# A change to a kernel

A Trainium2 kernel in raw Bass. Each change is traced through the code before it is run; then its result is given, and at the end why.

## The inputs

From the reference program:

~~~python
kernel_name = 'mk_conv_preact_d4_conv_nchw16_39d9e1'
~~~

The reference program's inputs, by name, type and shape:

~~~text
x: float32 [8, 16, 512, 512]
L0_conv_w_experts: float32 [3, 16, 16, 3, 3]
L0_conv_bias: float32 [16]
L0_conv_fc_w: float32 [3, 16]
L0_conv_fc_b: float32 [3]
L1_conv_weight: float32 [16, 16, 3, 3]
L2_conv_weight: float32 [16, 16, 3, 3]
L3_conv_filter_w: float32 [16, 16, 5]
~~~

## The kernel

This version passes the check below. Parts that the changes do not touch are left out, as marked.

~~~python
import concourse.bass as bass
from concourse import mybir
from contextlib import ExitStack
N_IMG, C, H, W = 8, 16, 512, 512
P = 128
ROWS = P // C
BLOCKS = 4
UNITS = H // (ROWS * BLOCKS)
Q = 32
LAYERS = 4
PAD = 2
WP = W + 2 * PAD
SLOTS = 4
HALF = BLOCKS // 2
TAPS = 3
EXPERTS = 3
GROUP_EPS = 1e-5
SPLIT_SCALE = 64.0
SQUARE_COLS = 3 * TAPS * Q
DIAGONAL_COLS = 2 * TAPS * Q
OUTER, INNER = (0, 3), (1, 2)
SQUARE_PIECES = [(0, -1, 1, 0), (0, 0, 3, C), (1, 5, 3, 0), (1, 8, 1, 3 * C)]
DIAGONAL_PIECES = [(0, 0, -1), (0, 1, 0), (0, 2, 1), (0, 3, 2), (1, 0, 1), (1, 1, 2), (1, 2, 3), (1, 3, 4)]
def build(nc, x, experts, bands, averages, small, out):
    fp32, fp16 = mybir.dt.float32, mybir.dt.float16
    ALU, ACT, AX = mybir.AluOpType, mybir.ActivationFunctionType, mybir.AxisListType
    EXTRA = [0, 1, 1, 0]
    STEPS = [2 * UNITS + n for n in EXTRA]
    W_COLS = [SQUARE_COLS, SQUARE_COLS, SQUARE_COLS, DIAGONAL_COLS]
    DMA = 16
    ctx = ExitStack()
    with ctx:
        def sb(name, shape, dt):
            return ctx.enter_context(nc.sbuf_tensor(name, shape, dt))
        def sem(name):
            return ctx.enter_context(nc.semaphore(name))
        image = sb("image", [P, UNITS, BLOCKS, W], fp32)
        split = sb("split", [P, SLOTS, BLOCKS, 2, WP], fp16)
        windows = sb("windows", [P, 2, BLOCKS, 4, WP], fp16)
        normed = sb("normed", [P, 2, HALF, W], fp32)
# ... lines 41 to 49 left out
        mean = sb("mean", [P, 1], fp32)
# ... lines 51 to 56 left out
        scale = sb("scale", [P, 1], fp32)
        shift = sb("shift", [P, 1], fp32)
# ... lines 59 to 64 left out
        psum = ctx.enter_context(nc.psum_tensor("psum", [P, 2, BLOCKS, W], fp32))
        fc_w, fc_b, bias = tiny[:, 0:EXPERTS], tiny[:, EXPERTS:2 * EXPERTS], tiny[:, 2 * EXPERTS:2 * EXPERTS + 1]
        mean_ps, var_ps, logit_ps = psum[:, 0, 0, 0:1], psum[:, 0, 1, 0:1], psum[:, 0, 2, 0:EXPERTS]
        stage = image[:, UNITS - 1, :, :].rearrange("p b w -> p (b w)")
        x_in = [sem(f"x_in{k}") for k in range(4)]
        x_out = [sem(f"x_out{k}") for k in range(4)]
        windows_in = [sem(f"windows_in{k}") for k in range(4)]
        row0_in = sem("row0_in")
        consts_in = sem("consts_in")
        bands_in = sem("bands_in")
        fixed_high = sem("fixed_high")
        fixed_low = sem("fixed_low")
        filled = sem("filled")
        high_done = sem("high_done")
        low_done = sem("low_done")
        split_done = sem("split_done")
# ... lines 81 to 87 left out
        var_done = sem("var_done")
        var_eps_done = sem("var_eps_done")
        root_done = sem("root_done")
        scalars_done = sem("scalars_done")
        zed_done = sem("zed_done")
        logit_done = sem("logit_done")
        top_done = sem("top_done")
# ... lines 95 to 98 left out
        dve_step = sem("dve_step")
        block = ctx.enter_context(nc.Block())
        def halves(img, layer, i, k, h):
            return img * (2 * LAYERS * UNITS) + i * 8 + (2 * layer * UNITS + 2 * k + h)
        def step_in_layer(layer, i, k, h):
            first_unit = isinstance(i, int) and i == 0 and k == 0
            return 2 * k + h + (0 if first_unit else EXTRA[layer])
        def step(img, layer, i, k, h):
            return img * sum(STEPS) + i * 8 + (sum(STEPS[:layer]) + step_in_layer(layer, i, k, h) + 1)
        def edge_step(img, layer):
            return img * sum(STEPS) + (sum(STEPS[:layer]) + 3)
        def window_dmas(layer, k):
            pieces, split_ones = (16 // 2, 2) if layer < 3 else (len(DIAGONAL_PIECES), 1)
            return pieces + (split_ones if k in (0, 3) else 0)
        def windows_level(img, layer, i, k):
            in_image = sum(4 * window_dmas(l, k) for l in range(LAYERS))
            before = sum(4 * window_dmas(l, k) for l in range(layer))
            return img * (DMA * in_image) + i * (DMA * window_dmas(layer, k)) + DMA * (before + window_dmas(layer, k))
        def x_level(img, i):
            return img * (4 * BLOCKS * DMA) + (i * (BLOCKS * DMA) + BLOCKS * DMA)
        def dram_rows(t, img, i, k, b):
            v = t[bass.ds(img, 1)].rearrange("o c (i k b r) w -> (o r) c i k b w", k=4, b=BLOCKS, r=ROWS)
            return v[:, :, bass.ds(i, 1), k, b, :]
        def image_block(i, k, b):
            return image[:, :, :, :].rearrange("p (i k) b w -> p i k b w", k=4)[:, bass.ds(i, 1), k, b, :]
        def image_half(i, k, h, n=HALF):
            v = image[:, :, :, :].rearrange("p u b w -> p (u b) w")
            return v[:, bass.ds(i * (4 * BLOCKS) + (k * BLOCKS + h * HALF), n), :]
        @block.sync
        def _(sp):
            def load_unit(img, i, k):
                for b in range(BLOCKS):
                    sp.dma_start(image_block(i, k, b), dram_rows(x, img, i, k, b)).then_inc(x_in[k], DMA)
            def store_unit(img, i, k):
                for b in range(BLOCKS):
                    sp.dma_start(dram_rows(out, img, i, k, b), image_block(i, k, b)).then_inc(x_out[k], DMA)
            def runs(t, first, n, start, step_size, count, length):
                a = t[first:first + n]
                return bass.AP(a.tensor, a.offset + start, [[a.ap[0][0], n], [step_size, count], [1, length]])
            def sources(layer, u, k, side, first, row):
                at = lambda slot, b: (slot % SLOTS * BLOCKS + b) * (2 * WP)
                if side == 0:
                    return [(0, BLOCKS, split, first, at(k, 0))]
                if side < 0:
                    inside = (1, BLOCKS - 1, split, first, at(k, 0))
                    if k > 0:
                        return [(0, BLOCKS, split, first, at(k, 0) - 2 * WP)]
                    if u > 0:
                        return [(0, 1, split, first, at(SLOTS - 1, BLOCKS - 1)), inside]
                    if layer == 0:
                        return [(0, 1, split, C, at(k, 0)), inside]
                    return [(0, 1, wrap, 7 * C if layer < 3 else Q, 0), inside]
                inside = (0, BLOCKS - 1, split, first, at(k, 1))
                if k < 3:
                    return [(0, BLOCKS, split, first, at(k, 1))]
                if u < UNITS - 1:
                    return [inside, (BLOCKS - 1, 1, split, first, at(0, 0))]
                if layer == 0:
                    return [inside, (BLOCKS - 1, 1, split, 6 * C, at(k, BLOCKS - 1))]
                return [inside, (BLOCKS - 1, 1, wrap, 0 if layer < 3 else Q, 0)]
            def fetch_windows(layer, u, k):
                n_dmas, slot = 0, k % 2 * BLOCKS * 4 * WP
                if layer < 3:
                    for window, row, n_rows, into in SQUARE_PIECES:
                        side = row // ROWS
                        for part in range(2):
                            for b, n, t, first, at in sources(layer, u, k, side, row % ROWS * C, row):
                                sp.dma_start(runs(windows, into + part * 4 * C, n_rows * C, slot + (b * 4 + window) * WP, 4 * WP, n, WP),
                                             runs(t, first, n_rows * C, at + part * WP, 2 * WP, n, WP)).then_inc(windows_in[k], DMA)
                                n_dmas += 1
                else:
                    for window, g, quadrant in DIAGONAL_PIECES:
                        skew = 2 * (g - 1) - 3
                        c0 = max(0, -PAD - skew)
                        c1 = min(WP, W + PAD - skew)
                        for b, n, t, first, at in sources(layer, u, k, quadrant // 4, quadrant % 4 * Q, None):
                            sp.dma_start(runs(windows, g * Q, Q, slot + (b * 4 + window * 2) * WP + c0, 4 * WP, n, WP + c1 - c0),
                                         runs(t, first, Q, at + c0 + skew + PAD, 2 * WP, n, WP + c1 - c0)).then_inc(windows_in[k], DMA)
                            n_dmas += 1
                assert n_dmas == window_dmas(layer, k)
            def windows_step(img, layer, i, k, u):
                if u >= 2:
                    level = sp.to_reg(halves(img, layer, i, k - 1, 0))
                    sp.wait_ge(bands_in, DMA)
                    sp.wait_ge(conv_done, level)
                level = sp.to_reg(step(img, layer, i, k + 1, 0) if u < UNITS - 1 else step(img, layer, i, k, 1))
                sp.wait_ge(bands_in, DMA)
                sp.wait_ge(split_done, level)
                fetch_windows(layer, u, k)
            def store_step(img, i, k):
                level = sp.to_reg(halves(img, 3, i, k, 2))
                sp.wait_ge(bands_in, DMA)
                sp.wait_ge(y_done, level)
                store_unit(img, i, k)
            def reload_step(img, i, k):
                with sp.If(img < N_IMG - 1):
                    level = sp.to_reg(x_level(img, i))
                    sp.wait_ge(bands_in, DMA)
                    sp.wait_ge(x_out[k], level)
                    level = sp.to_reg(x_level(img, i + 3))
                    sp.wait_ge(bands_in, DMA)
                    sp.wait_ge(x_in[k], level)
                    load_unit(nc.s_assert_within(img + 1, 1, N_IMG - 1, skip_runtime_bounds_check_because="only images before the last come here"), i, k)
            sp.dma_start(stage[:, 0:sum(W_COLS[1:])], bands).then_inc(bands_in, DMA)
            for u in range(UNITS):
                i, k = divmod(u, 4)
                if u >= 4:
                    sp.wait_ge(x_in[k], x_level(0, i - 1))
                if u == UNITS - 1:
                    sp.wait_ge(fixed_low, 3)
                load_unit(0, i, k)
                if u == 3:
                    sp.dma_start(group_avg[:, :], averages).then_inc(consts_in, DMA)
                    sp.dma_start(tiny[:, :], small).then_inc(consts_in, DMA)
                    sp.dma_start(expert_w[:, :, :], experts).then_inc(consts_in, DMA)
            sp.wait_ge(filled, 1)
            with sp.Fori(0, N_IMG) as img:
                for layer in range(3):
                    windows_step(img, layer, 0, 0, 0)
                    if layer > 0:
                        sp.dma_start(wrap[0:C, :, :], split[0:C, 0, 0, :, :]).then_inc(row0_in, DMA)
                        level = sp.to_reg(img * (2 * DMA) + layer * DMA)
                        sp.wait_ge(bands_in, DMA)
                        sp.wait_ge(row0_in, level)
                    for u in range(1, 4):
# ... lines 224 to 229 left out
                for u in range(4):
                    windows_step(img, 3, 0, u, u)
                    if u >= 2:
                        store_step(img, 0, u - 2)
                    if u >= 3:
                        reload_step(img, 0, u - 3)
                with sp.Fori(1, 3) as i:
                    for k in range(4):
                        windows_step(img, 3, i, k, 4 + k)
                        store_step(img, *((i, k - 2) if k >= 2 else (i - 1, k + 2)))
                        reload_step(img, *((i, k - 3) if k >= 3 else (i - 1, k + 1)))
                for u in range(12, UNITS + 2):
                    if u < UNITS:
                        windows_step(img, 3, 3, u % 4, u)
                    store_step(img, *divmod(u - 2, 4))
                    reload_step(img, *divmod(u - 3, 4))
                reload_step(img, *divmod(UNITS - 1, 4))
            for k in range(4):
                sp.wait_ge(x_out[k], x_level(N_IMG - 1, 3))
        @block.gpsimd
        def _(pool):
            def pad_columns(layer, t):
                def col(w, n=1):
                    return t[..., PAD + w:PAD + w + n] if len(t.shape) == 3 else t[:, :, :, PAD + w:PAD + w + n]
                if layer == 3:
                    nc.gpsimd.memset(col(-2, 2), 0.0)
                    return nc.gpsimd.memset(col(W, 2), 0.0)
                left, right = (1, W - 2) if layer == 0 else (W - 1, 0)
                nc.gpsimd.tensor_copy(col(-1), col(left))
                return nc.gpsimd.tensor_copy(col(W), col(right))
            def pad_half(img, layer, i, k, h):
                level = pool.to_reg(step(img, layer, i, k, h))
                pool.wait_ge(filled, 1)
                pool.wait_ge(low_done, level)
                pad_columns(layer, split[:, k, HALF * h:HALF * h + HALF, :, :]).then_inc(split_done, 1)
            nc.gpsimd.memset(wrap[:, :, :], 0.0)
            nc.gpsimd.memset(windows[:, :, :, :, :], 0.0)
            for col in (0, WP - PAD):
                nc.gpsimd.memset(split[:, :, :, :, col:col + PAD], 0.0)
            nc.gpsimd.memset(ones[:, :], 1.0)
            nc.gpsimd.memset(minus_half[:, :], -0.5).then_inc(filled, 1)
            pool.wait_ge(filled, 1)
            with pool.Fori(0, N_IMG) as img:
                for layer in range(LAYERS):
                    pool.wait_ge(var_eps_done, img * LAYERS + layer + 1)
                    nc.gpsimd.tensor_tensor(root[:, :], var_eps[:, :], minus_half[:, :], ALU.pow).then_inc(root_done, 1)
                    for h in range(2):
                        pad_half(img, layer, 0, 0, h)
                    if EXTRA[layer]:
                        level = pool.to_reg(edge_step(img, layer))
                        pool.wait_ge(filled, 1)
                        pool.wait_ge(low_done, level)
                        pad_columns(layer, wrap[:, :, :]).then_inc(split_done, 1)
                    for k in range(1, 4):
                        for h in range(2):
                            pad_half(img, layer, 0, k, h)
                    with pool.Fori(1, 4) as i:
                        for k in range(4):
                            for h in range(2):
                                pad_half(img, layer, i, k, h)
        @block.scalar
        def _(act):
            def normalize(into, source, partitions=slice(0, P)):
                return nc.scalar.activation(into, source, ACT.Identity, bias=shift[partitions, :], scale=scale[partitions, :])
            def high_half(img, layer, i, k, h):
                n = step_in_layer(layer, i, k, h)
                if not (isinstance(i, int) and i == 0 and n < 2):
                    act.wait_ge(low_done, step(img, layer, i, k, h) - 2)
                source = image_half(i, k, h)
                normalize(normed[:, n % 2, :, :], source)
                normalize(split[:, k, HALF * h:HALF * h + HALF, 0, PAD:PAD + W], source).then_inc(high_done, 1)
            def high_unit(img, layer, i, k, wait_slot):
                if wait_slot:
                    act.wait_ge(conv_done, halves(img, layer, i - 1, k, 2))
                    act.wait_ge(windows_in[(k + 1) % 4], windows_level(img, layer, i - 1 if k < 3 else i, (k + 1) % 4))
                for h in range(2):
                    high_half(img, layer, i, k, h)
                if layer == 0:
                    level = act.to_reg(step(img, layer, i, k, 1))
                    act.wait_ge(bands_in, DMA)
                    act.wait_ge(high_done, level)
                    whole = image_half(i, k, 0, BLOCKS)
                    nc.scalar.activation(whole, whole, ACT.Identity, bias=bias, scale=1.0).then_inc(bias_done, 1)
            act.wait_ge(bands_in, DMA)
            at = 0
            for layer in (1, 2, 3):
                nc.scalar.activation(weights[layer][:, 0, :], stage[:, at:at + W_COLS[layer]], ACT.Copy,
                                     scale=SPLIT_SCALE).then_inc(fixed_high, 1)
                at += W_COLS[layer]
            with act.Fori(0, N_IMG) as img:
                for layer in range(LAYERS):
                    act.wait_ge(scalars_done, img * LAYERS + layer + 1)
                    for k in range(4):
                        high_unit(img, layer, 0, k, False)
                        if layer == 0 and k == 0:
                            act.wait_ge(top_done, img + 1)
                            nc.scalar.activation(expd[:, :], logits[:, :], ACT.Exp, bias=top[:, 1:2], scale=1.0,
                                                 accum_out=total[:, 0:1]).then_inc(exp_done, 1)
                            act.wait_ge(mixed_done, img + 1)
                            nc.scalar.copy(weights[0][:, 0, :], mixed_w[:, :]).then_inc(mix_high, 1)
                        if EXTRA[layer] and k == 0:
                            edge = slice(3 * Q, 4 * Q)
                            source = image[edge, UNITS - 1, BLOCKS - 1, :]
                            act.wait_ge(low_done, edge_step(img, layer) - 2)
                            normalize(normed[edge, 0, 0, :], source, edge)
                            normalize(wrap[edge, 0, PAD:PAD + W], source, edge).then_inc(high_done, 1)
                    with act.Fori(1, 4) as i:
                        for k in range(4):
                            high_unit(img, layer, i, k, True)
        @block.vector
        def _(dve):
            SMALL_STEPS = 4 * LAYERS + 6
            def low_half(img, layer, i, k, h):
                n = step_in_layer(layer, i, k, h) % 2
                dve.wait_ge(high_done, step(img, layer, i, k, h))
                nc.vector.tensor_tensor(split[:, k, HALF * h:HALF * h + HALF, 1, PAD:PAD + W], normed[:, n, :, :],
                                        split[:, k, HALF * h:HALF * h + HALF, 0, PAD:PAD + W],
                                        ALU.subtract).then_inc(low_done, 1)
            def low_unit(img, layer, i, k):
                low_half(img, layer, i, k, 0)
                low_half(img, layer, i, k, 1)
            def statistics(i, k, h):
                v = stats[:, :, :, :].rearrange("p u b s -> p (u b) s")
                for b in range(HALF):
                    block_no = i * (4 * BLOCKS) + (k * BLOCKS + h * HALF + b)
                    last = nc.vector.bn_stats(v[:, bass.ds(block_no, 1), :].rearrange("p o s -> p (o s)"),
                                              image[:, :, :, :].rearrange("p u b w -> p (u b) w")[:, bass.ds(block_no, 1), :].rearrange("p o w -> p (o w)"))
                last.then_inc(stats_done, 1)
            def output_unit(img, layer, i, k):
                for h in range(2):
                    dve.wait_ge(conv_done, halves(img, layer, i, k, h + 1))
                    if layer == 0:
                        dve.wait_ge(bias_done, img * UNITS + i * 4 + (k + 1))
                    x_half = image_half(i, k, h)
                    nc.vector.scalar_tensor_tensor(x_half, psum[:, k % 2, HALF * h:HALF * h + HALF, :], 1.0 / SPLIT_SCALE ** 2,
                                                   x_half, ALU.mult, ALU.add).then_inc(y_done, 1)
                    if layer < 3:
                        dve.wait_ge(y_done, halves(img, layer, i, k, h + 1))
                        statistics(i, k, h)
            def next_statistics(img, i, k):
                with dve.If(img < N_IMG - 1):
                    dve.wait_ge(x_in[k], x_level(img, i + 4))
                    statistics(i, k, 0)
                    statistics(i, k, 1)
            at = 0
            for layer in (1, 2, 3):
                dve.wait_ge(fixed_high, layer)
                nc.vector.scalar_tensor_tensor(weights[layer][:, 1, :], stage[:, at:at + W_COLS[layer]], SPLIT_SCALE,
                                               weights[layer][:, 0, :], ALU.mult, ALU.subtract).then_inc(fixed_low, 1)
                at += W_COLS[layer]
            for u in range(UNITS):
                i, k = divmod(u, 4)
                dve.wait_ge(x_in[k], x_level(0, i))
                statistics(i, k, 0)
                statistics(i, k, 1)
            dve.wait_ge(consts_in, 3 * DMA)
            with dve.Fori(0, N_IMG) as img:
                done = [0]
                def small(instruction):
                    done[0] += 1
                    instruction.then_inc(dve_step, 1)
                    dve.wait_ge(dve_step, img * SMALL_STEPS + done[0])
                for layer in range(LAYERS):
                    level = dve.to_reg(halves(img, layer, 4, 0, 0))
                    dve.wait_ge(consts_in, 3 * DMA)
                    dve.wait_ge(stats_done, level)
                    nc.vector.bn_aggr(agg[:, :], stats[:, :, :, :].rearrange("p u b s -> p (u b s)")).then_inc(agg_done, 1)
                    dve.wait_ge(mean_done, img * LAYERS + layer + 1)
                    nc.vector.tensor_copy(mean[:, :], mean_ps)
                    small(nc.vector.tensor_tensor(dev[:, :], agg[:, 0:1], mean_ps, ALU.subtract))
                    nc.vector.scalar_tensor_tensor(var_p[:, :], dev[:, :], dev[:, :], agg[:, 1:2],
                                                   ALU.mult, ALU.add).then_inc(var_p_done, 1)
                    dve.wait_ge(var_done, img * LAYERS + layer + 1)
                    nc.vector.tensor_scalar(var_eps[:, :], var_ps, GROUP_EPS, None, ALU.add).then_inc(var_eps_done, 1)
                    dve.wait_ge(root_done, img * LAYERS + layer + 1)
                    small(nc.vector.scalar_tensor_tensor(newton[:, 0:1], root[:, :], var_eps[:, :], root[:, :],
                                                         ALU.mult, ALU.mult))
                    small(nc.vector.tensor_scalar(newton[:, 1:2], newton[:, 0:1], -0.5, 1.5, ALU.mult, ALU.add))
                    small(nc.vector.scalar_tensor_tensor(scale[:, :], root[:, :], SPLIT_SCALE, newton[:, 1:2],
                                                         ALU.mult, ALU.mult))
                    nc.vector.scalar_tensor_tensor(shift[:, :], mean[:, :], -1.0, scale[:, :],
                                                   ALU.mult, ALU.mult).then_inc(scalars_done, 1)
                    if layer == 0:
                        nc.vector.tensor_scalar(zed[:, :], fc_w, dev[:, :], scale[:, :], ALU.mult, ALU.mult).then_inc(zed_done, 1)
                        dve.wait_ge(logit_done, img + 1)
                        small(nc.vector.scalar_tensor_tensor(logits[:, :], logit_ps, 1.0 / (SPLIT_SCALE * ROWS), fc_b,
                                                             ALU.mult, ALU.add))
                        small(nc.vector.reduce_max(top[:, 0:1], logits[:, :], AX.X))
                        nc.vector.tensor_scalar(top[:, 1:2], top[:, 0:1], -1.0, None, ALU.mult).then_inc(top_done, 1)
                        low_unit(img, layer, 0, 0)
                        dve.wait_ge(exp_done, img + 1)
                        small(nc.vector.reciprocal(total[:, 1:2], total[:, 0:1]))
                        small(nc.vector.tensor_scalar(routing[:, :], expd[:, :], total[:, 1:2], SPLIT_SCALE, ALU.mult, ALU.mult))
# ... lines 423 to 425 left out
                        nc.vector.scalar_tensor_tensor(mixed_w[:, :], expert_w[:, 2, :], routing[:, 2:3], mixed_w[:, :],
                                                       ALU.mult, ALU.add).then_inc(mixed_done, 1)
                        dve.wait_ge(mix_high, img + 1)
                        nc.vector.tensor_tensor(weights[0][:, 1, :], mixed_w[:, :], weights[0][:, 0, :],
                                                ALU.subtract).then_inc(mix_low, 1)
                    else:
                        low_unit(img, layer, 0, 0)
                        if EXTRA[layer]:
                            edge = slice(3 * Q, 4 * Q)
                            dve.wait_ge(high_done, edge_step(img, layer))
                            nc.vector.tensor_tensor(wrap[edge, 1, PAD:PAD + W], normed[edge, 0, 0, :],
                                                    wrap[edge, 0, PAD:PAD + W], ALU.subtract).then_inc(low_done, 1)
                    low_unit(img, layer, 0, 1)
                    low_unit(img, layer, 0, 2)
                    def four_units(i, first):
                        for k in range(4):
                            low_unit(img, layer, *((i, 3) if k == 0 else (i + 1, k - 1)))
                            output_unit(img, layer, i, k)
                            if layer == 3 and (k >= 2 or not first):
                                next_statistics(img, *((i, k - 2) if k >= 2 else (i - 1, k + 2)))
                    four_units(0, True)
                    with dve.Fori(1, 3) as i:
                        four_units(i, False)
                    for k in range(4):
                        if k == 0:
                            low_unit(img, layer, 3, 3)
                        output_unit(img, layer, 3, k)
                        if layer == 3:
                            next_statistics(img, *divmod(12 + k - 2, 4))
                    if layer == 3:
                        next_statistics(img, 3, 2)
                        next_statistics(img, 3, 3)
                assert done[0] == SMALL_STEPS
        @block.tensor
        def _(pe):
            PRODUCTS = ((0, 0), (0, 1), (1, 0))
            def inner_products(layer, k, b, q):
                w = weights[layer][:, :, :].rearrange("p s (m t n) -> p s m t n", m=3, n=Q)
                return [(w[:, w_part, q, t, :], split[:, k, b, x_part, PAD + t - 1:PAD + t - 1 + W])
                        for t in range(TAPS) for w_part, x_part in PRODUCTS]
            def outer_products(layer, k, b, q):
                w = weights[layer][:, :, :].rearrange("p s (m t n) -> p s m t n", m=3, n=Q)
                return [(w[:, w_part, 0, t, :], windows[:, k % 2, b, OUTER.index(q), PAD + t - 1:PAD + t - 1 + W])
                        for t in range(TAPS) for w_part in range(2)]
            def diagonal_products(k, b, q):
                w = weights[3][:, :, :].rearrange("p s (m t n) -> p s m t n", m=2, n=Q)
                first = 3 - 2 * (q % 2)
                return [(w[:, w_part, q % 2, t, :], windows[:, k % 2, b, q // 2 * 2 + x_part, first + t - 1:first + t - 1 + W])
                        for t in range(TAPS) for w_part, x_part in PRODUCTS]
# ... lines 475 to 482 left out
            def conv_unit(img, layer, i, k):
                first_unit = isinstance(i, int) and i == 0 and k == 0
                for h in range(2):
                    if not (isinstance(i, int) and i == 0 and k < 2):
                        pe.wait_ge(y_done, halves(img, layer, i, k - 2, h + 1))
                    if first_unit and layer < 3:
                        pe.wait_ge(split_done, step(img, layer, i, k, h))
                        for b in range(HALF * h, HALF * h + HALF):
                            multiply(k, b, {q: inner_products(layer, k, b, q) for q in INNER})
                if not first_unit and layer < 3:
                    pe.wait_ge(split_done, step(img, layer, i, k, 1))
                pe.wait_ge(windows_in[k], windows_level(img, layer, i, k))
                for h in range(2):
                    for b in range(HALF * h, HALF * h + HALF):
                        if layer == 3:
                            products = {q: diagonal_products(k, b, q) for q in range(4)}
                        else:
                            products = {q: outer_products(layer, k, b, q) for q in OUTER}
                            if not first_unit:
                                products.update({q: inner_products(layer, k, b, q) for q in INNER})
                        last = multiply(k, b, products)
                    last.then_inc(conv_done, 1)
            pe.wait_ge(filled, 1)
            pe.wait_ge(consts_in, 3 * DMA)
            pe.wait_ge(fixed_low, 3)
            with pe.Fori(0, N_IMG) as img:
                for layer in range(LAYERS):
                    pe.wait_ge(agg_done, img * LAYERS + layer + 1)
                    nc.tensor.matmul(mean_ps, group_avg[:, :], agg[:, 0:1], start=True, stop=True).then_inc(mean_done, 1)
                    pe.wait_ge(var_p_done, img * LAYERS + layer + 1)
                    nc.tensor.matmul(var_ps, group_avg[:, :], var_p[:, :], start=True, stop=True).then_inc(var_done, 1)
                    if layer == 0:
                        pe.wait_ge(zed_done, img + 1)
                        nc.tensor.matmul(logit_ps, ones[:, :], zed[:, :], start=True, stop=True).then_inc(logit_done, 1)
                        pe.wait_ge(mix_low, img + 1)
                    pe.wait_ge(scalars_done, img * LAYERS + layer + 1)
                    for k in range(4):
                        conv_unit(img, layer, 0, k)
                    with pe.Fori(1, 4) as i:
                        for k in range(4):
                            conv_unit(img, layer, i, k)
def lay_out(L0_conv_w_experts, L0_conv_bias, L0_conv_fc_w, L0_conv_fc_b, L1_conv_weight, L2_conv_weight, L3_conv_filter_w):
    import numpy as np
    def window(w):
        m = np.zeros((2, 4, C, TAPS, 2, C), np.float32)
        for out_row in range(2):
            for kh in range(3):
                m[:, out_row + kh, :, :, out_row, :] = w[:, :, kh, :].transpose(1, 2, 0)
        return m.reshape(P, TAPS * Q)
    def inner(w, q):
        m = np.zeros((ROWS, C, TAPS, 2, C), np.float32)
        for out_row in range(2):
            for kh in range(3):
                m[2 * q + out_row + kh - 1, :, :, out_row, :] = w[:, :, kh, :].transpose(1, 2, 0)
        return m.reshape(P, TAPS * Q)
    def square(w):
        return np.concatenate([window(w)] + [inner(w, q) for q in INNER], axis=1)
    def diagonal(f):
        m = np.zeros((4, 2, C, 2, TAPS, 2, C), np.float32)
        for g in range(4):
            for row in range(2):
                for place in range(2):
                    for out_row in range(2):
                        tap = 2 * (g - 1 - place) + row - out_row
                        if -2 <= tap <= 2:
                            m[g, row, :, place, row - out_row + 1, out_row, :] = f[:, :, tap + 2].T
        return m.reshape(P, DIAGONAL_COLS)
    experts = np.stack([square(w) for w in L0_conv_w_experts], axis=1)
    bands = np.concatenate([square(L1_conv_weight[:, :, ::-1, ::-1]), square(L2_conv_weight[:, :, ::-1, ::-1]),
                            diagonal(L3_conv_filter_w)], axis=1)
    partition = np.arange(P)
    group = (partition % C) // 2
    group_avg = np.where(group[:, None] == group[None, :], np.float32(1.0 / (P // (C // 2))), np.float32(0.0))
    small = np.zeros((P, 2 * EXPERTS + 1), np.float32)
    for r in range(ROWS):
        small[C * r:C * r + C, 0:EXPERTS] = L0_conv_fc_w.T
        small[C * r:C * r + C, EXPERTS:2 * EXPERTS] = L0_conv_fc_b
        small[C * r:C * r + C, 2 * EXPERTS] = L0_conv_bias
    return np.ascontiguousarray(experts), np.ascontiguousarray(bands), group_avg, small
def kernel(x, L0_conv_w_experts, L0_conv_bias, L0_conv_fc_w, L0_conv_fc_b, L1_conv_weight, L2_conv_weight, L3_conv_filter_w):
# ... lines 563 to 566 left out
                                       L1_conv_weight, L2_conv_weight, L3_conv_filter_w)]
    experts, bands, group_avg, small = lay_out(*weights)
    arrays = {"x": np.ascontiguousarray(x), "experts": experts, "bands": bands, "group_avg": group_avg, "small": small}
    nc = bacc.Bacc("TRN2", target_bir_lowering=False, num_devices=1, dynamic_dma_scratch_size=1024)
    aps = [nc.dram_tensor(n, a.shape, mybir.dt.from_np(a.dtype), kind="ExternalInput").ap() for n, a in arrays.items()]
    out = nc.dram_tensor("out", (N_IMG, C, H, W), mybir.dt.float32, kind="ExternalOutput").ap()
    build(nc, *aps, out)
# ... lines 574 to 576 left out
~~~

## The check

Each version is built for the chip and then run in the instruction-level simulator with its race detector on. The run must end, and the outputs must be finite and agree with the reference within bounds. A version can fail by a data race, a semaphore race, a deadlock, NaN or inf, wrong values, a read of memory that it has not written, or a refusal by the build. The simulator fills memory that was never written with NaN and refuses most reads of bytes that still belong to an earlier tile.

## Change 1, to the kernel above

~~~diff
--- before.py
+++ after.py
@@ -10,10 +10,12 @@
 LAYERS = 4
 PAD = 2
 WP = W + 2 * PAD
+EARLY = 2
 SLOTS = 4
 HALF = BLOCKS // 2
 TAPS = 3
 EXPERTS = 3
+SCRATCH = 4096
 GROUP_EPS = 1e-5
 SPLIT_SCALE = 64.0
 SQUARE_COLS = 3 * TAPS * Q
@@ -27,6 +29,7 @@
     EXTRA = [0, 1, 1, 0]
     STEPS = [2 * UNITS + n for n in EXTRA]
     W_COLS = [SQUARE_COLS, SQUARE_COLS, SQUARE_COLS, DIAGONAL_COLS]
+    SMALL_STEPS = (5 + 2 * EARLY) * LAYERS + 6 + sum(EXTRA)
     DMA = 16
     ctx = ExitStack()
     with ctx:
@@ -88,7 +91,6 @@
         var_done = sem("var_done")
         var_eps_done = sem("var_eps_done")
         root_done = sem("root_done")
-        scalars_done = sem("scalars_done")
         zed_done = sem("zed_done")
         logit_done = sem("logit_done")
         top_done = sem("top_done")
@@ -107,6 +109,8 @@
             return img * sum(STEPS) + i * 8 + (sum(STEPS[:layer]) + step_in_layer(layer, i, k, h) + 1)
         def edge_step(img, layer):
             return img * sum(STEPS) + (sum(STEPS[:layer]) + 3)
+        def scalars_step(layer):
+            return sum(5 + 2 * EARLY + EXTRA[l] + (6 if l == 0 else 0) for l in range(layer)) + 5
         def window_dmas(layer, k):
             pieces, split_ones = (16 // 2, 2) if layer < 3 else (len(DIAGONAL_PIECES), 1)
             return pieces + (split_ones if k in (0, 3) else 0)
@@ -126,16 +130,13 @@
             return v[:, bass.ds(i * (4 * BLOCKS) + (k * BLOCKS + h * HALF), n), :]
         @block.sync
         def _(sp):
-            def load_unit(img, i, k):
-                for b in range(BLOCKS):
-                    sp.dma_start(image_block(i, k, b), dram_rows(x, img, i, k, b)).then_inc(x_in[k], DMA)
             def store_unit(img, i, k):
                 for b in range(BLOCKS):
                     sp.dma_start(dram_rows(out, img, i, k, b), image_block(i, k, b)).then_inc(x_out[k], DMA)
             def runs(t, first, n, start, step_size, count, length):
                 a = t[first:first + n]
                 return bass.AP(a.tensor, a.offset + start, [[a.ap[0][0], n], [step_size, count], [1, length]])
-            def sources(layer, u, k, side, first, row):
+            def sources(layer, u, k, side, first):
                 at = lambda slot, b: (slot % SLOTS * BLOCKS + b) * (2 * WP)
                 if side == 0:
                     return [(0, BLOCKS, split, first, at(k, 0))]
@@ -156,49 +157,54 @@
                 if layer == 0:
                     return [inside, (BLOCKS - 1, 1, split, 6 * C, at(k, BLOCKS - 1))]
                 return [inside, (BLOCKS - 1, 1, wrap, 0 if layer < 3 else Q, 0)]
-            def fetch_windows(layer, u, k):
+            def fetch_windows(layer, u, k, side):
                 n_dmas, slot = 0, k % 2 * BLOCKS * 4 * WP
                 if layer < 3:
                     for window, row, n_rows, into in SQUARE_PIECES:
-                        side = row // ROWS
+                        if row // ROWS != side:
+                            continue
                         for part in range(2):
-                            for b, n, t, first, at in sources(layer, u, k, side, row % ROWS * C, row):
+                            for b, n, t, first, at in sources(layer, u, k, side, row % ROWS * C):
                                 sp.dma_start(runs(windows, into + part * 4 * C, n_rows * C, slot + (b * 4 + window) * WP, 4 * WP, n, WP),
                                              runs(t, first, n_rows * C, at + part * WP, 2 * WP, n, WP)).then_inc(windows_in[k], DMA)
                                 n_dmas += 1
                 else:
                     for window, g, quadrant in DIAGONAL_PIECES:
+                        if quadrant // 4 != side:
+                            continue
                         skew = 2 * (g - 1) - 3
                         c0 = max(0, -PAD - skew)
                         c1 = min(WP, W + PAD - skew)
-                        for b, n, t, first, at in sources(layer, u, k, quadrant // 4, quadrant % 4 * Q, None):
+                        for b, n, t, first, at in sources(layer, u, k, side, quadrant % 4 * Q):
                             sp.dma_start(runs(windows, g * Q, Q, slot + (b * 4 + window * 2) * WP + c0, 4 * WP, n, WP + c1 - c0),
                                          runs(t, first, Q, at + c0 + skew + PAD, 2 * WP, n, WP + c1 - c0)).then_inc(windows_in[k], DMA)
                             n_dmas += 1
-                assert n_dmas == window_dmas(layer, k)
+                return n_dmas
             def windows_step(img, layer, i, k, u):
                 if u >= 2:
                     level = sp.to_reg(halves(img, layer, i, k - 1, 0))
                     sp.wait_ge(bands_in, DMA)
                     sp.wait_ge(conv_done, level)
-                level = sp.to_reg(step(img, layer, i, k + 1, 0) if u < UNITS - 1 else step(img, layer, i, k, 1))
+                level = sp.to_reg(step(img, layer, i, k, 1))
                 sp.wait_ge(bands_in, DMA)
                 sp.wait_ge(split_done, level)
-                fetch_windows(layer, u, k)
+                n_dmas = fetch_windows(layer, u, k, 0)
+                if u == 0 and EXTRA[layer]:
+                    level = sp.to_reg(edge_step(img, layer))
+                    sp.wait_ge(bands_in, DMA)
+                    sp.wait_ge(split_done, level)
+                n_dmas += fetch_windows(layer, u, k, -1)
+                if u < UNITS - 1:
+                    level = sp.to_reg(step(img, layer, i, k + 1, 0))
+                    sp.wait_ge(bands_in, DMA)
+                    sp.wait_ge(split_done, level)
+                n_dmas += fetch_windows(layer, u, k, 1)
+                assert n_dmas == window_dmas(layer, k)
             def store_step(img, i, k):
                 level = sp.to_reg(halves(img, 3, i, k, 2))
                 sp.wait_ge(bands_in, DMA)
                 sp.wait_ge(y_done, level)
                 store_unit(img, i, k)
-            def reload_step(img, i, k):
-                with sp.If(img < N_IMG - 1):
-                    level = sp.to_reg(x_level(img, i))
-                    sp.wait_ge(bands_in, DMA)
-                    sp.wait_ge(x_out[k], level)
-                    level = sp.to_reg(x_level(img, i + 3))
-                    sp.wait_ge(bands_in, DMA)
-                    sp.wait_ge(x_in[k], level)
-                    load_unit(nc.s_assert_within(img + 1, 1, N_IMG - 1, skip_runtime_bounds_check_because="only images before the last come here"), i, k)
             sp.dma_start(stage[:, 0:sum(W_COLS[1:])], bands).then_inc(bands_in, DMA)
             for u in range(UNITS):
                 i, k = divmod(u, 4)
@@ -206,7 +212,8 @@
                     sp.wait_ge(x_in[k], x_level(0, i - 1))
                 if u == UNITS - 1:
                     sp.wait_ge(fixed_low, 3)
-                load_unit(0, i, k)
+                for b in range(BLOCKS):
+                    sp.dma_start(image_block(i, k, b), dram_rows(x, 0, i, k, b)).then_inc(x_in[k], DMA)
                 if u == 3:
                     sp.dma_start(group_avg[:, :], averages).then_inc(consts_in, DMA)
                     sp.dma_start(tiny[:, :], small).then_inc(consts_in, DMA)
@@ -231,19 +238,14 @@
                     windows_step(img, 3, 0, u, u)
                     if u >= 2:
                         store_step(img, 0, u - 2)
-                    if u >= 3:
-                        reload_step(img, 0, u - 3)
                 with sp.Fori(1, 3) as i:
                     for k in range(4):
                         windows_step(img, 3, i, k, 4 + k)
                         store_step(img, *((i, k - 2) if k >= 2 else (i - 1, k + 2)))
-                        reload_step(img, *((i, k - 3) if k >= 3 else (i - 1, k + 1)))
                 for u in range(12, UNITS + 2):
                     if u < UNITS:
                         windows_step(img, 3, 3, u % 4, u)
                     store_step(img, *divmod(u - 2, 4))
-                    reload_step(img, *divmod(u - 3, 4))
-                reload_step(img, *divmod(UNITS - 1, 4))
             for k in range(4):
                 sp.wait_ge(x_out[k], x_level(N_IMG - 1, 3))
         @block.gpsimd
@@ -262,6 +264,20 @@
                 pool.wait_ge(filled, 1)
                 pool.wait_ge(low_done, level)
                 pad_columns(layer, split[:, k, HALF * h:HALF * h + HALF, :, :]).then_inc(split_done, 1)
+            LOAD_LAG = 6
+            def divmod_unit(i, k):
+                return i + k // 4, k % 4
+            def reload_step(img, i, k):
+                with pool.If(img < N_IMG - 1):
+                    level = pool.to_reg(x_level(img, i))
+                    pool.wait_ge(filled, 1)
+                    pool.wait_ge(x_out[k], level)
+                    level = pool.to_reg(x_level(img, i + 3))
+                    pool.wait_ge(filled, 1)
+                    pool.wait_ge(x_in[k], level)
+                    following = nc.s_assert_within(img + 1, 1, N_IMG - 1, skip_runtime_bounds_check_because="only images before the last come here")
+                    for b in range(BLOCKS):
+                        pool.dma_start(image_block(i, k, b), dram_rows(x, following, i, k, b)).then_inc(x_in[k], DMA)
             nc.gpsimd.memset(wrap[:, :, :], 0.0)
             nc.gpsimd.memset(windows[:, :, :, :, :], 0.0)
             for col in (0, WP - PAD):
@@ -283,20 +299,27 @@
                     for k in range(1, 4):
                         for h in range(2):
                             pad_half(img, layer, 0, k, h)
-                    with pool.Fori(1, 4) as i:
+                    def four_units(i, first):
                         for k in range(4):
                             for h in range(2):
                                 pad_half(img, layer, i, k, h)
+                            if layer == 3 and not (first and k < LOAD_LAG - 4):
+                                reload_step(img, *divmod_unit(i, k - LOAD_LAG))
+                    four_units(1, True)
+                    with pool.Fori(2, 4) as i:
+                        four_units(i, False)
+                    if layer == 3:
+                        for u in range(UNITS - LOAD_LAG, UNITS):
+                            reload_step(img, *divmod(u, 4))
         @block.scalar
         def _(act):
             def normalize(into, source, partitions=slice(0, P)):
                 return nc.scalar.activation(into, source, ACT.Identity, bias=shift[partitions, :], scale=scale[partitions, :])
             def high_half(img, layer, i, k, h):
-                n = step_in_layer(layer, i, k, h)
-                if not (isinstance(i, int) and i == 0 and n < 2):
+                source = image_half(i, k, h)
+                if not (isinstance(i, int) and i == 0 and k < EARLY):
                     act.wait_ge(low_done, step(img, layer, i, k, h) - 2)
-                source = image_half(i, k, h)
-                normalize(normed[:, n % 2, :, :], source)
+                    normalize(normed[:, step_in_layer(layer, i, k, h) % 2, :, :], source)
                 normalize(split[:, k, HALF * h:HALF * h + HALF, 0, PAD:PAD + W], source).then_inc(high_done, 1)
             def high_unit(img, layer, i, k, wait_slot):
                 if wait_slot:
@@ -308,6 +331,10 @@
                     level = act.to_reg(step(img, layer, i, k, 1))
                     act.wait_ge(bands_in, DMA)
                     act.wait_ge(high_done, level)
+                    if isinstance(i, int) and i == 0 and k < EARLY:
+                        level = act.to_reg(step(img, layer, i, k, 1))
+                        act.wait_ge(bands_in, DMA)
+                        act.wait_ge(low_done, level)
                     whole = image_half(i, k, 0, BLOCKS)
                     nc.scalar.activation(whole, whole, ACT.Identity, bias=bias, scale=1.0).then_inc(bias_done, 1)
             act.wait_ge(bands_in, DMA)
@@ -318,7 +345,7 @@
                 at += W_COLS[layer]
             with act.Fori(0, N_IMG) as img:
                 for layer in range(LAYERS):
-                    act.wait_ge(scalars_done, img * LAYERS + layer + 1)
+                    act.wait_ge(dve_step, img * SMALL_STEPS + scalars_step(layer))
                     for k in range(4):
                         high_unit(img, layer, 0, k, False)
                         if layer == 0 and k == 0:
@@ -330,17 +357,24 @@
                         if EXTRA[layer] and k == 0:
                             edge = slice(3 * Q, 4 * Q)
                             source = image[edge, UNITS - 1, BLOCKS - 1, :]
-                            act.wait_ge(low_done, edge_step(img, layer) - 2)
-                            normalize(normed[edge, 0, 0, :], source, edge)
                             normalize(wrap[edge, 0, PAD:PAD + W], source, edge).then_inc(high_done, 1)
                     with act.Fori(1, 4) as i:
                         for k in range(4):
                             high_unit(img, layer, i, k, True)
         @block.vector
         def _(dve):
-            SMALL_STEPS = 4 * LAYERS + 6
+            done = [0]
+            def early_normalize(img, layer, into, source, partitions):
+                done[0] += 1
+                nc.vector.tensor_scalar(into, source, scale[partitions, :], shift[partitions, :],
+                                        ALU.mult, ALU.add).then_inc(dve_step, 1)
+                dve.wait_ge(dve_step, img * SMALL_STEPS + done[0])
             def low_half(img, layer, i, k, h):
                 n = step_in_layer(layer, i, k, h) % 2
+                if isinstance(i, int) and i == 0 and k < EARLY:
+                    if k > 0:
+                        dve.wait_ge(low_done, step(img, layer, i, k, h) - 2)
+                    early_normalize(img, layer, normed[:, n, :, :], image_half(i, k, h), slice(0, P))
                 dve.wait_ge(high_done, step(img, layer, i, k, h))
                 nc.vector.tensor_tensor(split[:, k, HALF * h:HALF * h + HALF, 1, PAD:PAD + W], normed[:, n, :, :],
                                         split[:, k, HALF * h:HALF * h + HALF, 0, PAD:PAD + W],
@@ -384,7 +418,7 @@
                 statistics(i, k, 1)
             dve.wait_ge(consts_in, 3 * DMA)
             with dve.Fori(0, N_IMG) as img:
-                done = [0]
+                done[0] = 0
                 def small(instruction):
                     done[0] += 1
                     instruction.then_inc(dve_step, 1)
@@ -407,8 +441,8 @@
                     small(nc.vector.tensor_scalar(newton[:, 1:2], newton[:, 0:1], -0.5, 1.5, ALU.mult, ALU.add))
                     small(nc.vector.scalar_tensor_tensor(scale[:, :], root[:, :], SPLIT_SCALE, newton[:, 1:2],
                                                          ALU.mult, ALU.mult))
-                    nc.vector.scalar_tensor_tensor(shift[:, :], mean[:, :], -1.0, scale[:, :],
-                                                   ALU.mult, ALU.mult).then_inc(scalars_done, 1)
+                    small(nc.vector.scalar_tensor_tensor(shift[:, :], mean[:, :], -1.0, scale[:, :],
+                                                         ALU.mult, ALU.mult))
                     if layer == 0:
                         nc.vector.tensor_scalar(zed[:, :], fc_w, dev[:, :], scale[:, :], ALU.mult, ALU.mult).then_inc(zed_done, 1)
                         dve.wait_ge(logit_done, img + 1)
@@ -432,6 +466,7 @@
                         low_unit(img, layer, 0, 0)
                         if EXTRA[layer]:
                             edge = slice(3 * Q, 4 * Q)
+                            early_normalize(img, layer, normed[edge, 0, 0, :], image[edge, UNITS - 1, BLOCKS - 1, :], edge)
                             dve.wait_ge(high_done, edge_step(img, layer))
                             nc.vector.tensor_tensor(wrap[edge, 1, PAD:PAD + W], normed[edge, 0, 0, :],
                                                     wrap[edge, 0, PAD:PAD + W], ALU.subtract).then_inc(low_done, 1)
@@ -515,7 +550,7 @@
                         pe.wait_ge(zed_done, img + 1)
                         nc.tensor.matmul(logit_ps, ones[:, :], zed[:, :], start=True, stop=True).then_inc(logit_done, 1)
                         pe.wait_ge(mix_low, img + 1)
-                    pe.wait_ge(scalars_done, img * LAYERS + layer + 1)
+                    pe.wait_ge(dve_step, img * SMALL_STEPS + scalars_step(layer))
                     for k in range(4):
                         conv_unit(img, layer, 0, k)
                     with pe.Fori(1, 4) as i:
@@ -567,7 +602,7 @@
                                        L1_conv_weight, L2_conv_weight, L3_conv_filter_w)]
     experts, bands, group_avg, small = lay_out(*weights)
     arrays = {"x": np.ascontiguousarray(x), "experts": experts, "bands": bands, "group_avg": group_avg, "small": small}
-    nc = bacc.Bacc("TRN2", target_bir_lowering=False, num_devices=1, dynamic_dma_scratch_size=1024)
+    nc = bacc.Bacc("TRN2", target_bir_lowering=False, num_devices=1, dynamic_dma_scratch_size=SCRATCH)
     aps = [nc.dram_tensor(n, a.shape, mybir.dt.from_np(a.dtype), kind="ExternalInput").ap() for n, a in arrays.items()]
     out = nc.dram_tensor("out", (N_IMG, C, H, W), mybir.dt.float32, kind="ExternalOutput").ap()
     build(nc, *aps, out)
~~~

### Trace

1. The diff, hunk by hunk.
   - Constants: `EARLY = 2`, `SCRATCH = 4096`. `SMALL_STEPS` moves to the top of `build`.
   - `scalars_done` is removed and `scalars_step(layer)` added; `dve_step` takes over.
   - `load_unit` and `reload_step` leave `sync`.
   - `fetch_windows` takes a `side`; `windows_step` waits on `split_done` up to three times.
   - The store loops lose their reloads; the first image's loads are written inline.
   - `gpsimd` gains `LOAD_LAG = 6`, `divmod_unit`, `reload_step` (DMAs into `image`, semaphore `x_in[k]`), `four_units` and a tail of six reloads.
   - `scalar` no longer writes `normed` for units 0 and 1 or the edge. The layer 0 bias waits on `low_done` for those units.
   - `vector` writes those `normed` halves itself through `early_normalize`.
   - `shift` goes through `small`; `tensor` waits on `dve_step`; the DMA scratch grows.

2. The `dve_step` count. Layer 0 has dev, newton 0, newton 1, scale and shift, which is 5, so `scalars_step(0)` = 5. The six further layer 0 steps must be logits, max, reciprocal, routing and two in the partly hidden mixing lines, the same 6 as the old `4 * LAYERS + 6`. Early halves give 4 per layer. Layer 0 totals 15, so `scalars_step(1)` = 20. Layer 1 adds 5 + 4 + 1 = 10, giving `scalars_step(2)` = 30 and `scalars_step(3)` = 40. `SMALL_STEPS` = 9·4 + 6 + 2 = 44, and layer 3 ends at 35 + 9 = 44. The counts agree.

3. `normed` under the new writer. In layer 1, n is 0 and 1 for unit 0, 2 for the edge, and 3 and 4 for unit 1. Unit 1 h=0 writes plane 1 after `low_done` base+2, and h=1 writes plane 0 after base+3, the edge subtraction. The scalar engine's first write is n=5, plane 1, after base+4, which is the n=3 subtraction. Does the edge write of plane 0 need a wait on the n=0 subtraction? Both are on the Vector engine, a strict FIFO by the Trainium skill's engine-queue description, and the n=1 normalize between them was waited for on `dve_step`. The write comes behind the read; each read after a write has a `dve_step` wait.

4. Layer 0 bias. `activation(whole, whole, ...)` overwrites image units 0 and 1, which the Vector engine now reads. For unit 0 the level is base+2. `low_unit(img, layer, 0, 0)` stands before `dve.wait_ge(exp_done, img + 1)` and needs only `high_done`, which both halves raise before the bias. So the wait is met, and the bias lands after the early reads. For unit 1 the level is base+4; `low_unit(img, layer, 0, 1)` follows the mixing, whose `mix_high` the scalar engine raises before it reaches unit 1. No cycle there.

5. Window fetches. For u=0 in layer 1 the waits are base+2 (side 0), base+3 (side -1, reads `wrap`) and base+4 (side 1, reads slot 1). In a middle trip u=6, side 0 and side -1 read slots 2 and 1, both covered by `step(.., k, 1)`, and side 1 waits for `step(.., k + 1, 0)`. At u=15 no third wait is needed, because side 1 reads only slot 3 and `wrap`. DMA counts: pieces by side still sum to 8, plus 2 or 1 for k in (0, 3), as `window_dmas` says. The three sides write separate row ranges of `windows`.

6. Reload indices on the Pool queue. Pool pads unit u, then reloads u-6. At i=1, k=0 and 1 are skipped. At k=2, `divmod_unit(1, -4)` = (0, 0), so unit 0 follows the pads of unit 6. At k=3 it gives (0, 1), unit 1 after unit 7. At i=2, k=0, -6 // 4 = -2 gives (0, 2), unit 2 after unit 8. At i=3, k=3 it gives unit 9, and the tail does 10 to 15. Each unit is loaded once, and the `x_in[k]` levels are ordered: unit 0 waits for 256, then raises it to 320.

7. Can the Pool queue reach the reload before something it depends on needs that reload? Its own waits are `x_out[0]` at 64 for unit 0, whose store is issued by sync after `windows_step` at u=2, which needs only unit 3's first half padded. That side is free. The stricter condition is the queue order: `pad_half` for unit 6 comes first, with `pool.wait_ge(low_done, level)`. For image 0, layer 3, h=0 this is `step` = (32 + 33 + 33) + 12 + 1 = 111.

8. Who raises `low_done` to 111? Only the Vector engine's `low_unit` of unit 6. Before the layer 3 loop it has run `low_unit` for units 0, 1 and 2. Then `four_units(0, True)` runs:
   - k=0: low unit 3, output unit 0.
   - k=1: low unit 4, output unit 1.
   - k=2: low unit 5, output unit 2, then `next_statistics(img, 0, 0)`.
   - k=3: low unit 6, output unit 3, then `next_statistics(img, 0, 1)`.

9. In `next_statistics(0, 0, 0)` the `If` is taken, as 0 < 7. It does `dve.wait_ge(x_in[k], x_level(img, i + 4))`, with `x_level(0, 4)` = 4·64 + 64 = 320. The initial loads give `x_in[0]` four units of 64, which is 256. The missing 64 can come only from the reload of unit 0, since `reload_step` has gone from sync. At this wait `low_done` stands at 98 + 12 = 110, unit 5's second half.

10. The circle: the Vector engine waits for `x_in[0]` ≥ 320. Pool must pad unit 6 before it issues that reload, and waits for `low_done` ≥ 111. That increment is in the Vector engine's next trip, behind its wait. Could another engine break it? The scalar engine can produce `high_done` for unit 6, but the subtraction is on the Vector queue alone. The general gap is the same: after output v the Vector engine has done low units up to v+3 and wants unit v-2, while Pool reloads v-2 only after padding v+4. A lag of 6 is one unit too many.

11. Other places. The old order on sync issued reload u-3 after store u-2, independent of any pad of unit u+3, so this edge is new. The scratch grows by 3 KiB; the visible large buffers (`image` 131072, `split` 33024, `windows` 33024, `normed` 8192 bytes) leave room for it, though the total has hidden declarations. The reload is a plain fp32 copy, which the Trainium skill's DMA page permits from GpSimd. Its target is safe behind `x_out[k]`.

12. Weighing. The counts, the `normed` planes, the bias wait and the window sides close. The wait circle in image 0, layer 3 does not depend on timing: it is reached on every schedule, before any output of units 3 onwards exists. The forecast is a hang, with Vector held on `x_in[0]` and Pool on `low_done`.

Verdict before the run: it deadlocks (chance of passing: 3 in 100).

### Result

The version deadlocked.

~~~text
DeadlockException: Deadlock detected!
simulate(): machine quiescent with 11 timeline(s) still parked — deadlock:
  Core 0: DVE waits for PL, PL waits for DVE.
  The program has branches, so an instruction said to be still to come may never run.
  Core 0: DVE is stuck at I-5653 (BNStats, kernel.py:389): x_in0 (Sem100) is 256 and must be >= 320. PL I-2168 (DMACopy, kernel.py:280) would add 16, but comes 12 instructions after I-2142, where PL is stuck; 11 more instructions would add to it.
  Core 0: PL is stuck at I-2142 (Memset, kernel.py:257): low_done (Sem119) is 110 and must be >= 111. DVE I-3805 (TensorTensor, kernel.py:379) adds 1 on each pass of its loop, and DVE is stuck in that loop at I-5653; 97 more instructions would add to it.
  Core 0: SP is stuck at I-1149 (DMACopy, kernel.py:179): split_done (Sem120) is 110 and must be >= 111. PL I-1582 (TensorCopy, kernel.py:261) adds 1 on each pass of its loop, and PL is stuck in that loop at I-2142; 97 more instructions
~~~

## Trying a fix

Step 10 found this circle. DVE I-5653 needs `x_in0` at 320 and finds 256; PL I-2142 needs `low_done` at 111 and finds 110. `LOAD_LAG = 5` puts reload v-2 directly after pads v+3, which the Vector engine has already enabled, and keeps reloads on Pool.

~~~diff
--- before.py
+++ after.py
@@ -265,5 +265,5 @@
                 pool.wait_ge(low_done, level)
                 pad_columns(layer, split[:, k, HALF * h:HALF * h + HALF, :, :]).then_inc(split_done, 1)
-            LOAD_LAG = 6
+            LOAD_LAG = 5
             def divmod_unit(i, k):
                 return i + k // 4, k % 4
~~~

Unit 0 now follows the pads of unit 5, with `low_done` at 110, before the Vector engine waits for 320. The first trip skips only k=0; the loops cover units 0 to 10 and the tail 11 to 15. Store u+4 follows Vector's statistics of unit u, hence Pool's `x_out` wait. The remaining risk is a hidden race or rounding fault in the moved normalization, which seems small against these closed orders. Chance of passing: 87 in 100.

The patched version stopped with an error in the simulator.

~~~text
RuntimeError: Attempt to update semaphore #100 x_in0 in software dma but it must start at 0 and instead its value is 256
~~~

### A second try, on top of the first

The first patch removed the deadlock; its hidden successor now shows. The new message names software DMA on `x_in0`, required to start at 0 but holding 256. The inline Sync loads put four units of 4·16 into `x_in[0]`, making 256, before Pool's first reload adds to it. Change 1's Pool `.then_inc(x_in[k], DMA)` set this off; the Trainium skill's DMA page requires a dedicated semaphore at 0 on first use. A repair can give all four slots' Pool reloads their own counters. `x_next[k]` starts at 0. Before unit i it holds `img`·256 + i·64, afterwards that plus 64, which is `x_level(img, i)`. Pool waits for the former, Vector for the latter. Returning loads to Sync would undo the change.

~~~diff
--- before.py
+++ after.py
@@ -71,4 +71,5 @@
         stage = image[:, UNITS - 1, :, :].rearrange("p b w -> p (b w)")
         x_in = [sem(f"x_in{k}") for k in range(4)]
+        x_next = [sem(f"x_next{k}") for k in range(4)]
         x_out = [sem(f"x_out{k}") for k in range(4)]
         windows_in = [sem(f"windows_in{k}") for k in range(4)]
@@ -273,10 +274,10 @@
                     pool.wait_ge(filled, 1)
                     pool.wait_ge(x_out[k], level)
-                    level = pool.to_reg(x_level(img, i + 3))
+                    level = pool.to_reg(img * (4 * BLOCKS * DMA) + i * (BLOCKS * DMA))
                     pool.wait_ge(filled, 1)
-                    pool.wait_ge(x_in[k], level)
+                    pool.wait_ge(x_next[k], level)
                     following = nc.s_assert_within(img + 1, 1, N_IMG - 1, skip_runtime_bounds_check_because="only images before the last come here")
                     for b in range(BLOCKS):
-                        pool.dma_start(image_block(i, k, b), dram_rows(x, following, i, k, b)).then_inc(x_in[k], DMA)
+                        pool.dma_start(image_block(i, k, b), dram_rows(x, following, i, k, b)).then_inc(x_next[k], DMA)
             nc.gpsimd.memset(wrap[:, :, :], 0.0)
             nc.gpsimd.memset(windows[:, :, :, :, :], 0.0)
@@ -403,5 +404,5 @@
             def next_statistics(img, i, k):
                 with dve.If(img < N_IMG - 1):
-                    dve.wait_ge(x_in[k], x_level(img, i + 4))
+                    dve.wait_ge(x_next[k], x_level(img, i))
                     statistics(i, k, 0)
                     statistics(i, k, 1)
~~~

Only Pool raises `x_next[k]`, so each starts at 0. Image 0 gives 64, 128, 192 and 256, and image 1 continues at 320, matching Vector's waits. Initial loads stay on `x_in[k]`; the path through statistics, outputs and `x_out[k]` orders a reload behind them. Four semaphores are added. Remaining risks are another software-DMA rule, the descriptor scratch, or a race hidden by this stop. Chance of passing: 84 in 100.

The patched version passed the check.

The run confirms both patches together: the circle is open and software DMA accepts `x_next[k]`. The patched version was not run on a chip. Both faults are cured. Given up is part of the slack on Pool, which may now wait for a store one pad earlier. "Returning loads to Sync would undo the change" is too wide: it would take back only the move of the reloads. The printed code shows no further place to mend.

## Why change 1 failed

The deciding rule comes from the code: each queue blocks at its wait, so nothing behind that wait may be what the wait needs. A chip would hang too, since neither wait can ever be met.

In the first kernel `reload_step` stood on the sync queue. Unit 0 was reloaded after `windows_step` of unit 3, which of the pads needs none beyond the first half of unit 4, and after the store of unit 1.

The second rule is about who counts. A software DMA's semaphore has to be at zero when such a DMA first uses it, so it cannot carry on a count that Sync's DMAs began. Before the change Sync issued the first loads and the reloads alike, and no software DMA used `x_in[k]`.

The trace in hindsight. The forecast of a hang was right. Steps 8 and 9 decided it, and step 10 closed the circle exactly as printed.

The trace missed the second fault. Step 6 follows `x_in[0]` from 256 to 320 without asking which kind of DMA adds each part, and step 11 settles the copy from GpSimd by its type alone. Neither asks whether the semaphore is at 0 at Pool's first DMA.

Step 7 is false in "needs only unit 3's first half padded": `windows_step` at u=2 also waits for `conv_done` 98, and the store waits for `y_done`. Step 5 is false in "separate row ranges of `windows`": side 0's piece `(1, 5, 3, 0)` and side -1's piece `(0, -1, 1, 0)` both start at partition 0 and are kept apart by their window index. Neither touches the circle.

Step 2 leaned on hidden mixing lines, step 11 on hidden declarations. The first two runs stopped before the end; the patched version ran through all images and passed.

To carry over. When a DMA issue moves to another engine's queue, list the waits that now stand before it there, and check, unit by unit, that none needs an increment which comes only after a wait for that DMA, on whichever queue. Then check the semaphore: where the move turns a hardware DMA into a software one, the semaphore must be at 0 when a software DMA first uses it. If other DMAs have raised it by then, give the software DMAs a counter of their own and recompute each level waited for.
